# A change to a kernel

A Trainium2 kernel in raw Bass. Each change is traced through the code before it is run; then its result is given, and at the end why.

## The inputs

The reference program's inputs, by name, type and shape:

~~~text
x: float32 [1250, 1024]
src: int32 [21250]
dst: int32 [21250]
edge_weight: float32 [21250]
L0_gnn_bias: float32 [1024]
L1_gnn_rms_w: float32 [1024]
L1_gnn_W_down: float32 [1024, 256]
L1_gnn_Wl: float32 [256, 256]
L1_gnn_Wr: float32 [256, 256]
L1_gnn_att: float32 [4, 64]
L1_gnn_W_up: float32 [256, 1024]
L2_gnn_W: float32 [1024, 1024]
L2_gnn_b: float32 [1024]
L3_gnn_W_self0: float32 [1024, 1024]
L3_gnn_W_neigh0: float32 [1024, 1024]
L3_gnn_b0: float32 [1024]
L3_gnn_W_self1: float32 [1024, 1024]
L3_gnn_W_neigh1: float32 [1024, 1024]
L3_gnn_b1: float32 [1024]
~~~

## The kernel

This version passes the check below. Parts that the changes do not touch are left out, as marked.

~~~python
from contextlib import ExitStack
import concourse.bass as bass
from concourse import mybir
DT = mybir.dt
F32, F32R, BF16, I32 = DT.float32, DT.float32r, DT.bfloat16, DT.int32
ALU = mybir.AluOpType
ACT = mybir.ActivationFunctionType
AX = mybir.AxisListType
P = 128
NODES, EDGES = 1250, 21250
FEAT, HID, HEADS = 1024, 256, 4
HEAD_DIM = HID // HEADS
BLOCKS = -(-NODES // P)
ROWS = BLOCKS * P
KB = FEAT // P
HALF = 512
# ... lines 17 to 33 left out
class Memory:
    def __init__(self, nc, ctx, stage):
        self.nc, self.ctx, self.stage, self.named = nc, ctx, stage, []
    def sb(self, name, shape, dtype=F32):
        return self.ctx.enter_context(self.nc.sbuf_tensor(f"{self.stage}_{name}", shape, dtype))
    def ps(self, name, shape):
        return self.ctx.enter_context(self.nc.psum_tensor(f"{self.stage}_{name}", shape, F32))
# ... lines 41 to 43 left out
    def sems(self, name, n=2):
        return [self.sem(f"{name}{i}") for i in range(n)]
# ... lines 46 to 52 left out
def setup(nc, io, g):
    with ExitStack() as ctx:
# ... lines 55 to 61 left out
        last = m.sb("last", [P, BLOCKS])
# ... lines 63 to 74 left out
        loaded, made, ident_step = (m.sem(n) for n in "loaded made ident_step".split())
        found_ready, found_turned, most_ready, most_turned = (
            m.sem(n) for n in "found_ready found_turned most_ready most_turned".split())
        block = m.block()
        @block.sync
        def _(sp):
            for (_, dram, _), tile in zip(groups, dst_rows):
                sp.dma_start(tile[:, :], dram).then_inc(loaded, 16)
            sp.dma_start(dst_i[:, :], io["dst_cols"]).then_inc(loaded, 16)
            sp.dma_start(src_i[:, :], io["src_cols"]).then_inc(loaded, 16)
            sp.dma_start(g["weight"][:, :], io["weight_cols"]).then_inc(loaded, 16)
# ... lines 86 to 181 left out
def build_graph(nc, g, wt_hi, wt_lo):
    SLOTS = 2
    with ExitStack() as ctx:
# ... lines 185 to 196 left out
        hot_ready = m.sems("hot_ready")
        hot_free = m.sems("hot_free")
# ... lines 199 to 202 left out
        turned = m.sem("turned")
# ... lines 204 to 209 left out
        def _(sp):
            sp.sem_inc(turn_stored, 16)
# ... lines 212 to 254 left out
        def _(act):
            act.sem_inc(turn_out, 1)
            with act.Fori(0, BLOCKS) as j:
# ... lines 258 to 260 left out
                nc.scalar.activation(counts[:, :], count_ps[:, 0:ROWS], ACT.Copy,
                                     accum_out=g["degree"][:, bass.ds(j, 1)]).then_inc(counts_out, 1)
                act.wait_ge(turned, c)
                act.wait_ge(turn_stored, c16)
                nc.scalar.activation(counts_t[:, :, :], turn_ps[:, 0:ROWS].rearrange("p (b n) -> p b n", n=P),
                                     ACT.Copy).then_inc(turn_out, 1)
        @block.tensor
        def _(pe):
            pe.wait_ge(zeroed, 1)
            for u in range(SLOTS):
                pe.sem_inc(hot_free[u], 1)
            done = pe.alloc_register("build_pe")
            pe.reg_mov(done, 1)
            for j0, j1, with_weight in PARTS:
                with pe.Fori(j0, j1) as j:
# ... lines 276 to 283 left out
                    with pe.Fori(first, end) as i:
                        c = pe.snap(done)
                        for u in range(SLOTS):
                            pe.wait_ge(hot_ready[u], c)
                            for a, w in WIDTHS:
                                last = nc.tensor.matmul(count_ps[:, a:a + w], dst_hot[:, u, :],
                                                        src_hot[:, u, a:a + w], start=False, stop=False,
                                                        skip_group_check=True)
                            if with_weight:
                                for part in (dst_whi, dst_wlo):
                                    for a in (0, HALF):
                                        last = nc.tensor.matmul(weight_ps[:, a:a + HALF], part[:, u, :],
                                                                src_hot[:, u, a:a + HALF], start=False,
                                                                stop=False, skip_group_check=True)
                            last.then_inc(hot_free[u], 1)
                        pe.reg_add(done, done, 1)
                    c = pe.snap(j + 1)
                    for a, w in WIDTHS:
                        last = nc.tensor.matmul(count_ps[:, a:a + w], zero[:, 0:P], zero[:, 0:w], start=False,
                                                stop=True, skip_group_check=True)
                    last.then_inc(summed, 1)
                    pe.wait_ge(counts_out, c)
                    pe.wait_ge(turn_out, c)
                    for b in range(BLOCKS):
                        last = nc.tensor.transpose(turn_ps[:, b * P:(b + 1) * P],
                                                   counts[:, b * P:(b + 1) * P], g["ident"][:, :])
                    last.then_inc(turned, 1)
                    if with_weight:
                        pe.wait_ge(weight_out, c)
def skewed(engine, early, late):
    early(0, 0, 1)
    with engine.Fori(0, BLOCKS // 2 - 1) as i:
        n = engine.snap(i + 1)
        more = engine.snap(i + 2)
        early(i * 2 + 1, 1, n)
        late(i * 2, 0, n)
        early(i * 2 + 2, 0, more)
        late(i * 2 + 1, 1, n)
    early(BLOCKS - 1, 1, BLOCKS // 2)
    late(BLOCKS - 2, 0, BLOCKS // 2)
    late(BLOCKS - 1, 1, BLOCKS // 2)
def plain(engine, step):
    with engine.Fori(0, BLOCKS // 2) as i:
        n = engine.snap(i + 1)
        step(i * 2, 0, n)
        step(i * 2 + 1, 1, n)
def times16(engine, n):
    return 16 * n if isinstance(n, int) else engine.snap(n * 16)
def plus(engine, n, k):
    return n + k if isinstance(n, int) else engine.snap(n + k)
def rows(dram, tile):
    return dram[bass.ds(tile * P, P), :]
# ... lines 336 to 341 stand in the diff
        self.loads.append((dram, tiles, ready, free))
        return tiles, ready, free
    def store(self, name, dram):
        tiles = self.m.sb(name, [P, 2, FEAT])
# ... lines 346 to 352 stand in the diff
        def load(tile, u, n):
            for dram, tiles, ready, free in self.loads:
                sp.wait_ge(free[u], n)
                dst = tiles[:, u]
                if len(dst.shape) == 3:
                    dst = dst.rearrange("p b n -> p (b n)")
                sp.dma_start(dst.bitcast(F32), rows(dram, tile)).then_inc(ready[u], 16)
        def store(tile, u, n):
            sp.wait_ge(ready_out[u], n)
# ... lines 362 to 367 stand in the diff
            for u in range(2):
                load(i * 2 + u, u, n)
                store(i * 2 - 2 + u, u, before)
        for u in range(2):
            store(BLOCKS - 2 + u, u, BLOCKS // 2)
# ... lines 373 to 414 stand in the diff
        self.stats = m.sb("ln_stats", [P, 2, 6])
        self.mean_var = m.sb("ln_mean_var", [P, 2])
        self.rstd = m.sb("ln_rstd", [P, 1])
        self.var_ready, self.std_ready = m.sem("ln_var_ready"), m.sem("ln_std_ready")
    def root(self, act, nc, g, n):
# ... lines 420 to 422 left out
    def program(self, dve, nc, out, x, n):
        for h in range(2):
            nc.vector.bn_stats(self.stats[:, h, :], x[:, h * HALF:(h + 1) * HALF])
        dve.drain()
        nc.vector.bn_aggr(self.mean_var[:, :], self.stats[:, :, :]).then_inc(self.var_ready, 1)
        dve.wait_ge(self.std_ready, n)
        nc.vector.reciprocal(self.rstd[:, :], self.rstd[:, :])
        dve.drain()
        return nc.vector.tensor_scalar(out, x, self.mean_var[:, 0:1], self.rstd[:, :], ALU.subtract,
                                       ALU.mult)
# ... lines 433 to 442 stand in the diff
        xt_lo = m.sb("xt_lo", [P, 2, KB, P], F32R)
        norm = Norm(m) if weight_parts else None
        xt_ps = [m.ps(f"xt_ps{u}", [P, KB * P]) for u in range(2)]
# ... lines 446 to 451 stand in the diff
        y_ps_free = m.sems("y_ps_free")
        hi_kept = m.sems("hi_kept")
        block = m.block()
# ... lines 455 to 467 stand in the diff
                    last = nc.tensor.transpose(xt_ps[u][:, k * P:(k + 1) * P], x[:, u, k * P:(k + 1) * P],
                                               g["ident"][:, :])
                last.then_inc(turned[u], 1)
# ... lines 471 to 486 stand in the diff
            def keep(tile, u, n):
                early(tile, u, n)
                nc.scalar.activation(parts_out[0][:, bass.ds(tile, 1), :], x[:, u, :], ACT.Copy)\
                    .then_inc(hi_kept[u], 1)
            if norm:
                skewed(act, early, lambda tile, u, n: norm.root(act, nc, g, plus(act, tile, 1)))
            else:
# ... lines 494 to 525 stand in the diff
                    dve.drain()
                    dve.sem_inc(y_ready[u], 1)
            skewed(dve, early, late)
def graph_stage(nc, g, name, parts, y_d, weight_d, scale, kind, added_d=None, bias_d=None, x_d=None):
    with ExitStack() as ctx:
        m = Memory(nc, ctx, name)
        w = WeightSplit(m, "w", weight_d, FEAT)
        moves = Moves(m)
        counts, counts_ready, counts_free = moves.load("counts", g["counts_d"], [BLOCKS, P], F32R)
        if kind != "gcn":
            added, added_ready, added_free = moves.load("added", added_d, [FEAT])
        if kind != "hidden":
            x, x_ready, x_free = moves.load("x", x_d, [FEAT])
        y, y_ready, y_stored = moves.store("y", y_d)
        if kind == "gcn":
            bias = m.sb("bias", [P, FEAT])
            bias_ready = m.sem("bias_ready")
        mean = m.sb("mean", [P, FEAT])
        mean_hi = m.sb("mean_hi", [P, KB, P], F32R)
        mean_lo = m.sb("mean_lo", [P, KB, P], F32R)
        norm = Norm(m) if kind != "hidden" else None
        sum_ps = m.ps("sum_ps", [P, FEAT])
        turn_ps = m.ps("turn_ps", [P, KB * P])
        y_ps = [m.ps(f"y_ps{u}", [P, FEAT]) for u in range(2)]
        mean_ready = m.sem("mean_ready")
        turned = m.sem("turned")
        hi_ready = m.sem("hi_ready")
        lo_ready = m.sem("lo_ready")
        multiplied = m.sems("multiplied")
        y_ps_free = m.sems("y_ps_free")
        ready_to_relu = m.sems("ready_to_relu")
        block = m.block()
        @block.sync
# ... lines 559 to 566 stand in the diff
                whole, n16 = plus(pe, tile, 1), times16(pe, n)
                pe.wait_ge(counts_ready[u], n16)
                pe.wait_ge(mean_ready, whole)
                for a in (0, HALF):
                    terms = [(counts[:, u, k, :], part[:, k, a:a + HALF]) for part in parts
                             for k in range(BLOCKS)]
                    if kind == "gcn":
                        terms += [(g["ident_r"][:, :],
                                   part[:, bass.ds(tile, 1), a:a + HALF].rearrange("p b n -> p (b n)"))
                                  for part in parts]
                    for t, (c, r) in enumerate(terms):
                        last = nc.tensor.matmul(sum_ps[:, a:a + HALF], c, r, start=(t == 0),
                                                stop=(t == len(terms) - 1))
                last.then_inc(counts_free[u], 1)
            def turn(tile, u, n):
                whole = plus(pe, tile, 2)
                pe.wait_ge(mean_ready, whole)
                for k in range(KB):
                    last = nc.tensor.transpose(turn_ps[:, k * P:(k + 1) * P], mean[:, k * P:(k + 1) * P],
                                               g["ident"][:, :])
                last.then_inc(turned, 1)
            def multiply(tile, u, n):
# ... lines 589 to 598 stand in the diff
                turn(i * 2, 0, n)
                add_up(i * 2 + 1, 1, n)
                multiply(i * 2, 0, n)
                turn(i * 2 + 1, 1, n)
                add_up(i * 2 + 2, 0, more)
                multiply(i * 2 + 1, 1, n)
            turn(BLOCKS - 2, 0, BLOCKS // 2)
            add_up(BLOCKS - 1, 1, BLOCKS // 2)
            multiply(BLOCKS - 2, 0, BLOCKS // 2)
            turn(BLOCKS - 1, 1, BLOCKS // 2)
            multiply(BLOCKS - 1, 1, BLOCKS // 2)
        @block.scalar
        def _(act):
            w.high(act, nc)
            def take_mean(tile, u, n):
                more = plus(act, n, 1)
                done = plus(act, tile, 1)
                act.wait_ge(counts_free[u], more)
                act.wait_ge(turned, done)
                nc.scalar.activation(mean[:, :], sum_ps[:, :], ACT.Copy, scale=scale[:, bass.ds(tile, 1)])\
                    .then_inc(mean_ready, 1)
            def take_turned(tile, u, n):
                more = plus(act, tile, 2)
                act.wait_ge(turned, more)
                act.wait_ge(multiplied[1 - u], n)
                nc.scalar.activation(mean_hi[:, :, :].rearrange("p b n -> p (b n)"), turn_ps[:, :], ACT.Copy)\
                    .then_inc(hi_ready, 1)
            def root(tile):
                if norm:
                    norm.root(act, nc, g, plus(act, tile, 1))
            for u in range(2):
                act.sem_inc(counts_free[u], 1)
            act.sem_inc(turned, 1)
            act.sem_inc(multiplied[1], 1)
            take_mean(0, 0, 1)
            with act.Fori(0, BLOCKS // 2 - 1) as i:
                n = act.snap(i + 1)
                more = act.snap(i + 2)
                take_turned(i * 2, 0, n)
                take_mean(i * 2 + 1, 1, n)
                root(i * 2)
                take_turned(i * 2 + 1, 1, n)
                take_mean(i * 2 + 2, 0, more)
                root(i * 2 + 1)
            take_turned(BLOCKS - 2, 0, BLOCKS // 2)
            take_mean(BLOCKS - 1, 1, BLOCKS // 2)
            root(BLOCKS - 2)
            take_turned(BLOCKS - 1, 1, BLOCKS // 2)
            root(BLOCKS - 1)
        @block.vector
        def _(dve):
            w.low(dve, nc)
            for u in range(2):
                dve.sem_inc(y_ps_free[u], 1)
                if kind != "gcn":
                    dve.sem_inc(added_free[u], 1)
                if kind != "hidden":
                    dve.sem_inc(x_free[u], 1)
            if kind == "gcn":
                dve.wait_ge(bias_ready, 16)
            def step(tile, u, n):
                whole = dve.snap(tile + 1)
                more = dve.snap(n + u)
                n16 = times16(dve, n)
                dve.wait_ge(hi_ready, whole)
                nc.vector.tensor_tensor(mean_lo[:, :, :].rearrange("p b n -> p (b n)"), turn_ps[:, :],
                                        mean_hi[:, :, :].rearrange("p b n -> p (b n)").bitcast(F32),
# ... lines 666 to 668 left out
                if kind == "gcn":
                    dve.wait_ge(x_ready[u], n16)
                    dve.wait_ge(multiplied[u], more)
                    nc.vector.tensor_tensor(out, y_ps[u][:, :], bias[:, :], ALU.add)\
                        .then_inc(y_ps_free[u], 1)
                    dve.drain()
                    nc.vector.scalar_tensor_tensor(out=out, in0=out, scalar=0.0, in1=x[:, u, :], op0=ALU.max,
                                                   op1=ALU.add).then_inc(x_free[u], 1)
                else:
                    dve.wait_ge(added_ready[u], n16)
                    dve.wait_ge(multiplied[u], more)
                    nc.vector.tensor_tensor(out, y_ps[u][:, :], added[:, u, :], ALU.add)\
                        .then_inc(y_ps_free[u], 1)
                    dve.drain()
                    dve.sem_inc(added_free[u], 1)
# ... lines 684 to 687 left out
                    nc.vector.tensor_tensor(out, out, x[:, u, :], ALU.add).then_inc(x_free[u], 1)
                dve.drain()
                norm.program(dve, nc, out, out, whole).then_inc(y_ready[u], 1)
            plain(dve, step)
def project_stage(nc, g, x_d, rms_d, down_d, left_d, right_d, xl_d, xr):
    with ExitStack() as ctx:
        m = Memory(nc, ctx, "project")
        rms_w = m.sb("rms_w", [P, KB])
        w = WeightSplit(m, "down", down_d, HID, scale=rms_w)
        KH = HID // P
        left = WeightSplit(m, "left", left_d, HID, blocks=KH)
        right = WeightSplit(m, "right", right_d, HID, blocks=KH)
        x = m.sb("x", [P, 2, FEAT])
        square = m.sb("square", [P, FEAT])
        rms = m.sb("rms", [P, 2])
        down = m.sb("down", [P, HID])
        xl = m.sb("xl", [P, 2, HID])
        xt_hi = m.sb("xt_hi", [P, KB, P], F32R)
        xt_lo = m.sb("xt_lo", [P, KB, P], F32R)
        dt_hi = m.sb("dt_hi", [P, KH, P], F32R)
        dt_lo = m.sb("dt_lo", [P, KH, P], F32R)
        xt_ps = m.ps("xt_ps", [P, KB * P])
        down_ps = m.ps("down_ps", [P, HID])
        dt_ps = m.ps("dt_ps", [P, HID])
        xl_ps = m.ps("xl_ps", [P, HID])
        xr_ps = m.ps("xr_ps", [P, HID])
        names = "rms_ready turned squared hi_ready lo_ready multiplied down_ready down_turned dt_hi_ready " \
                "dt_lo_ready xl_whole xl_ready xr_ready"
        s = {n: m.sem(n) for n in names.split()}
        x_ready = m.sems("x_ready")
        xl_stored = m.sems("xl_stored")
        block = m.block()
        @block.sync
        def _(sp):
            sp.dma_start(rms_w[:, :], rms_d).then_inc(s["rms_ready"], 16)
            for u in range(2):
                sp.sem_inc(xl_stored[u], 16)
                sp.dma_start(x[:, u, :], rows(x_d, u)).then_inc(x_ready[u], 16)
            w.load(sp)
            left.load(sp)
            right.load(sp)
# ... lines 729 to 731 left out
            with sp.Fori(0, BLOCKS // 2 - 1) as i:
                for u in range(2):
                    store(i * 2 + u, u)
                    sp.dma_start(x[:, u, :], rows(x_d, i * 2 + 2 + u)).then_inc(x_ready[u], 16)
            for u in range(2):
                store(BLOCKS - 2 + u, u)
            for u in range(2):
# ... lines 739 to 746 stand in the diff
                for k in range(KB):
                    last = nc.tensor.transpose(xt_ps[:, k * P:(k + 1) * P], x[:, u, k * P:(k + 1) * P],
# ... lines 749 to 755 stand in the diff
                                               g["ident"][:, :])
# ... lines 757 to 764 stand in the diff
        def _(act):
            act.wait_ge(s["rms_ready"], 16)
            for split in (w, left, right):
                split.high(act, nc)
            def step(tile, u, n):
                c = act.snap(tile + 1)
                act.wait_ge(x_ready[u], times16(act, n))
                act.wait_ge(s["turned"], c)
                nc.scalar.activation(xt_hi[:, :, :].rearrange("p b n -> p (b n)"), xt_ps[:, :], ACT.Copy)\
# ... lines 774 to 776 left out
                nc.scalar.activation(rms[:, 1:2], rms[:, 0:1], ACT.Sqrt, scale=1.0 / FEAT,
                                     bias=g["rms_eps"][:, :]).then_inc(s["squared"], 1)
                act.wait_ge(s["down_turned"], c)
                nc.scalar.activation(dt_hi[:, :, :].rearrange("p b n -> p (b n)"), dt_ps[:, :], ACT.Copy)\
                    .then_inc(s["dt_hi_ready"], 1)
                act.wait_ge(s["xl_whole"], c)
                act.wait_ge(xl_stored[u], times16(act, n))
                nc.scalar.activation(xl[:, u, :], xl_ps[:, :], ACT.Copy).then_inc(s["xl_ready"], 1)
            plain(act, step)
        @block.vector
        def _(dve):
            dve.sem_inc(s["xr_ready"], 1)
            for split in (w, left, right):
                split.low(dve, nc)
            def step(tile, u, n):
                c = dve.snap(tile + 1)
                dve.wait_ge(s["hi_ready"], c)
                nc.vector.tensor_tensor(xt_lo[:, :, :].rearrange("p b n -> p (b n)"), xt_ps[:, :],
                                        xt_hi[:, :, :].rearrange("p b n -> p (b n)").bitcast(F32),
# ... lines 796 to 799 left out
                dve.wait_ge(s["multiplied"], c)
                nc.vector.tensor_scalar(down[:, :], down_ps[:, :], rms[:, 1:2], None, ALU.mult)\
                    .then_inc(s["down_ready"], 1)
                dve.wait_ge(s["dt_hi_ready"], c)
                nc.vector.tensor_tensor(dt_lo[:, :, :].rearrange("p b n -> p (b n)"), dt_ps[:, :],
                                        dt_hi[:, :, :].rearrange("p b n -> p (b n)").bitcast(F32),
                                        ALU.subtract).then_inc(s["dt_lo_ready"], 1)
                dve.wait_ge(s["xl_whole"], c)
                nc.vector.tensor_copy(xr[:, bass.ds(tile, 1), :].rearrange("p b n -> p (b n)"), xr_ps[:, :])\
                    .then_inc(s["xr_ready"], 1)
            plain(dve, step)
def attention_stage(nc, g, att_d, dst_pairs_d, xl_d, edge_xl_d, xr, mixed_d):
    KH = HID // P
    VISITS = BLOCKS * (QUADS + 1)
    with ExitStack() as ctx:
        m = Memory(nc, ctx, "attention")
        att = m.sb("att", [P, KH])
        ones = m.sb("ones", [P, P])
        att_wide = m.sb("att_wide", [P, HEADS, P], F32R)
        att_cols = m.sb("att_cols", [P, KH, HEADS])
        dst_all = m.sb("dst_all", [P, (PAIRS + BLOCKS) * PAIR], I32)
        xr_hi = m.sb("xr_hi", [P, HID], F32R)
        xr_lo = m.sb("xr_lo", [P, HID], F32R)
        node_max = m.sb("node_max", [P, BLOCKS, HEADS])
        tile_max = m.sb("tile_max", [P, HEADS])
        zero = m.sb("zero", [P, HID + HEADS])
        inverse = m.sb("inverse", [P, HEADS])
        mixed = m.sb("mixed", [P, HID])
        index = m.sb("index", [P, BATCH_TILES], I32)
        fetched = [m.sb(f"fetched{k}", [P, HID]) for k in range(BATCH_TILES)]
# ... lines 830 to 832 left out
        got = slots("got", [P, 2, HID])
        hot_t = slots("hot_t", [P, PAIR], F32R)
        mask = slots("mask", [P, PAIR], BF16)
        scaled = slots("scaled", [P, KH * PAIR])
        bent = slots("bent", [P, KH * PAIR])
        bent_r = slots("bent_r", [P, KH * PAIR], F32R)
        back = slots("back", [P, 2, HID])
# ... lines 840 to 842 left out
        weighted = slots("weighted", [P, 2, HID + HEADS])
        message_ps = [m.ps(f"message_ps{s}", [P, KH, PAIR]) for s in range(2)]
        spread_ps = [m.ps(f"spread_ps{s}", [P, HEADS, PAIR]) for s in range(2)]
        small_ps = m.ps("small_ps", [P, 2, HEADS])
        mix_ps = m.ps("mix_ps", [P, HID + HEADS])
        score_ps = [small_ps[:, :, :], mix_ps[:, 0:2 * HEADS].rearrange("p (u h) -> p u h", h=HEADS)]
        max_ps = [spread_ps[s][:, 0, 0:2 * HEADS].rearrange("p (u h) -> p u h", h=HEADS) for s in range(2)]
        a = {n: m.sems(f"a_{n}") for n in
             "got_ready hot_ready mask_ready message_ready scaled_ready bent_ready bent_r_ready spread_ready "
             "maxed score_kept".split()}
        b = {n: m.sems(f"b_{n}") for n in
             "back_ready hot_max_ready max_spread shift_ready exp_ready pool_weighted dve_weighted "
             "mixed_in".split()}
        gathered = g["gathered"]
        edges_stored, index_ready = m.sems("edges_stored", BATCH_TILES), m.sem("index_ready")
        loaded, zeroed, wide_ready, xr_ready = (m.sem(n) for n in "loaded zeroed wide_ready xr_ready".split())
        block_mixed, block_out, mixed_stored, maxima_whole, scores_whole, passed, batches_passed = (
            m.sem(n) for n in "block_mixed block_out mixed_stored maxima_whole scores_whole passed batches_passed".split())
# ... lines 861 to 897 left out
        def hot_by_edge(dve, tiles, free, ready):
            def make(s, pair, j, n):
                dve.wait_ge(free[s], n)
                nc.vector.tensor_scalar(tiles[s][:, :], dst_all[:, bass.ds(pair * PAIR, PAIR)],
                                        g["node"][:, bass.ds(j, 1)], None, ALU.is_equal)\
                    .then_inc(ready[s], 1)
# ... lines 904 to 915 left out
        def _(sp):
            sp.dma_start(att[:, :], att_d).then_inc(loaded, 16)
            sp.dma_start(dst_all[:, :], dst_pairs_d.partition_broadcast(P)).then_inc(loaded, 16)
            sp.sem_inc(mixed_stored, 16)
            def load_pair(tiles, s, pair, ready):
                sp.dma_start(tiles[s][:, :, :], edge_xl_d[bass.ds(pair * PAIR, PAIR), :]
                             .rearrange("(u p) n -> p u n", p=P)).then_inc(ready[s], 16)
            def load(j, s, pair, n, loops, following):
                if loops:
                    sp.wait_ge(a["message_ready"][s], n)
                    sp.dma_start(got[s][:, 0, :], rows(xl_d, j)).then_inc(a["got_ready"][s], 16)
                    return
                sp.wait_ge(a["message_ready"][s], n)
                load_pair(got, s, pair, a["got_ready"])
            def store_batches(j):
# ... lines 931 to 940 left out
                sp.sem_inc(batches_passed, 1)
# ... lines 942 to 956 left out
        def _(pool):
# ... lines 958 to 961 left out
            with pool.Fori(0, stores_of(pool, BLOCKS - 1)[1]) as t:
                before16 = pool.snap(t * 16)
                copied = [pool.snap(t * BATCH_TILES + k + 1) for k in range(BATCH_TILES)]
                for k in range(BATCH_TILES):
                    pool.wait_ge(edges_stored[k], before16)
                    pool.sem_inc(passed, 1)
# ... lines 968 to 970 left out
                    pool.sem_inc(passed, 1)
# ... lines 972 to 974 left out
            def weigh(j, s, n):
                more, n16 = plus(pool, n, 1), times16(pool, n)
                pool.wait_ge(b["exp_ready"][s], more)
# ... lines 978 to 981 left out
        def _(dve):
# ... lines 983 to 991 left out
            for s in range(2):
                nc.vector.memset(back[s][:, :, :], 0.0)
                for sem in (a["maxed"], a["bent_ready"], b["shift_ready"]):
                    dve.sem_inc(sem[s], 1)
            dve.sem_inc(block_out, 1)
            dve.drain()
            dve.sem_inc(wide_ready, 1)
# ... lines 999 to 1020 left out
            dve.sem_inc(maxima_whole, 1)
            ahead_max = hot_by_edge(dve, hot_max, b["max_spread"], b["hot_max_ready"])
            def shift_and_weigh(j, s, pair, n, loops, following):
                more, n16 = dve.snap(n + 1), times16(dve, n)
                ahead_max(j, s, pair, n, loops, following)
                dve.wait_ge(b["exp_ready"][s], n)
                dve.wait_ge(b["max_spread"][s], more)
# ... lines 1028 to 1036 left out
                dve.wait_ge(b["exp_ready"][s], more)
# ... lines 1038 to 1054 left out
        def _(act):
            for s in range(2):
                for sem in (a["mask_ready"], a["score_kept"], b["exp_ready"]):
                    act.sem_inc(sem[s], 1)
            def bend(j, s, pair, n, loops, following):
                more = act.snap(n + 1)
                act.wait_ge(a["message_ready"][s], more)
                nc.scalar.activation(scaled[s][:, :], message_ps[s][:, :, :].rearrange("p k e -> p (k e)"),
                                     ACT.Copy, scale=SLOPE).then_inc(a["scaled_ready"][s], 1)
# ... lines 1064 to 1066 left out
                act.wait_ge(a["bent_ready"][s], more)
# ... lines 1068 to 1075 left out
            act.sem_inc(scores_whole, 1)
            def exponentials(j, s, pair, n, loops, following):
                more = act.snap(n + 1)
                act.wait_ge(b["mixed_in"][s], n)
                act.wait_ge(b["shift_ready"][s], more)
# ... lines 1081 to 1084 left out
        def _(pe):
            for s in range(2):
                for sem in (a["message_ready"], a["spread_ready"], b["max_spread"], b["mixed_in"]):
                    pe.sem_inc(sem[s], 1)
            pe.wait_ge(wide_ready, HEADS + 1)
            def messages(j, s, pair, n, loops, following):
                blocks, n16 = pe.snap(j + 1), times16(pe, n)
# ... lines 1092 to 1095 left out
                pe.wait_ge(xr_ready, blocks)
                for u in range(1 if loops else 2):
                    for k in range(KH):
# ... lines 1099 to 1102 left out
                for k in range(KH):
                    for part in (xr_hi, xr_lo):
                        last = nc.tensor.matmul(message_ps[s][:, k, :], part[:, k * P:(k + 1) * P],
                                                hot_t[s][:, :], start=False,
                                                stop=(k == KH - 1 and part is xr_lo),
                                                skip_group_check=True)
                last.then_inc(a["message_ready"][s], 1)
            def score(j, s, n):
                more = pe.snap(n + 1)
                pe.wait_ge(a["maxed"][s], n)
                pe.wait_ge(a["score_kept"][s], n)
                pe.wait_ge(a["mask_ready"][s], more)
# ... lines 1115 to 1119 left out
                for u in range(2):
                    for k in range(KH):
                        nc.tensor.matmul(score_ps[s][:, u, :],
                                         bent[s][:, k * PAIR + u * P:k * PAIR + (u + 1) * P],
                                         att_cols[:, k, :], start=(u == 0 and k == 0),
                                         stop=(u == 1 and k == KH - 1), skip_group_check=True)
                for h in range(HEADS):
                    k = h * HEAD_DIM // P
                    last = nc.tensor.matmul(spread_ps[s][:, h, :], att_wide[:, h, :],
                                            bent_r[s][:, k * PAIR:(k + 1) * PAIR], start=False,
                                            stop=(h % 2 == 1), skip_group_check=True)
                last.then_inc(a["spread_ready"][s], 1)
            visits(pe, early=messages, late=score)
# ... lines 1133 to 1138 left out
            def maxima(j, s, pair, n, loops, following):
# ... lines 1140 to 1142 left out
                for u in range(2):
                    last = nc.tensor.matmul(max_ps[s][:, u, :], hot_max[s][:, u * P:(u + 1) * P],
                                            node_max[:, bass.ds(j, 1), :].rearrange("p b h -> p (b h)"),
                                            start=(u == 0), stop=(u == 1), skip_group_check=True)
                last.then_inc(b["max_spread"][s], 1)
            def mix(j, s, n):
                pe.wait_ge(b["pool_weighted"][s], n)
                pe.wait_ge(b["dve_weighted"][s], n)
                for u in range(2):
                    last = nc.tensor.matmul(mix_ps[:, :], hot[s][:, u, :], weighted[s][:, u, :],
                                            start=False, stop=False, skip_group_check=True)
                last.then_inc(b["mixed_in"][s], 1)
# ... lines 1155 to 1157 left out
            visits(pe, early=maxima, late=mix, begin=begin, finish=finish)
def attention_out_stage(nc, g, mixed_d, up_d, x_d, y_d, parts):
    KH = HID // P
    with ExitStack() as ctx:
        m = Memory(nc, ctx, "attention_out")
        w = WeightSplit(m, "up", up_d, FEAT, blocks=KH)
        moves = Moves(m)
        x, x_ready, x_free = moves.load("x", x_d, [FEAT])
        mixed, mixed_ready, mixed_free = moves.load("mixed", mixed_d, [HID])
        y, y_ready, y_stored = moves.store("y", y_d)
        mt_hi = m.sb("mt_hi", [P, 2, KH, P], F32R)
        mt_lo = m.sb("mt_lo", [P, 2, KH, P], F32R)
        norm = Norm(m)
        mt_ps = [m.ps(f"mt_ps{u}", [P, HID]) for u in range(2)]
        y_ps = [m.ps(f"y_ps{u}", [P, FEAT]) for u in range(2)]
        hi_ready = m.sems("hi_ready")
        lo_ready = m.sems("lo_ready")
        multiplied = m.sems("multiplied")
        y_ps_free = m.sems("y_ps_free")
        part_ready = m.sems("part_ready")
# ... lines 1178 to 1191 stand in the diff
                    last = nc.tensor.transpose(mt_ps[u][:, k * P:(k + 1) * P],
                                               mixed[:, u, k * P:(k + 1) * P], g["ident"][:, :])
                last.then_inc(mixed_free[u], 1)
# ... lines 1195 to 1201 stand in the diff
        def _(act):
            w.high(act, nc)
            def early(tile, u, n):
                act.wait_ge(mixed_free[u], plus(act, n, 1))
                act.wait_ge(multiplied[u], n)
                nc.scalar.activation(mt_hi[:, u].rearrange("p b n -> p (b n)"), mt_ps[u][:, :], ACT.Copy)\
                    .then_inc(hi_ready[u], 1)
            def late(tile, u, n):
                norm.root(act, nc, g, plus(act, tile, 1))
                act.wait_ge(y_ready[u], n)
                nc.scalar.activation(parts[0][:, bass.ds(tile, 1), :].rearrange("p b n -> p (b n)"),
                                     y[:, u, :], ACT.Copy, scale=g["root"][:, bass.ds(tile, 1)])\
                    .then_inc(part_ready[u], 1)
            skewed(act, early, late)
        @block.vector
        def _(dve):
            w.low(dve, nc)
            for u in range(2):
                dve.sem_inc(y_ps_free[u], 1)
                dve.sem_inc(x_free[u], 1)
            def early(tile, u, n):
                dve.wait_ge(hi_ready[u], n)
                nc.vector.tensor_tensor(mt_lo[:, u].rearrange("p b n -> p (b n)"), mt_ps[u][:, :],
                                        mt_hi[:, u].rearrange("p b n -> p (b n)").bitcast(F32),
                                        ALU.subtract).then_inc(lo_ready[u], 1)
            def late(tile, u, n):
                more = plus(dve, n, 1)
                n16 = times16(dve, n)
                out = y[:, u, :]
                dve.wait_ge(y_stored[u], n16)
                dve.wait_ge(x_ready[u], n16)
                dve.wait_ge(multiplied[u], more)
                nc.vector.tensor_tensor(out, y_ps[u][:, :], x[:, u, :], ALU.add)\
                    .then_inc(y_ps_free[u], 1)
                dve.drain()
                dve.sem_inc(x_free[u], 1)
                norm.program(dve, nc, out, out, plus(dve, tile, 1)).then_inc(y_ready[u], 1)
                dve.drain()
                dve.wait_ge(part_ready[u], n)
                nc.vector.scalar_tensor_tensor(
                    out=parts[1][:, bass.ds(tile, 1), :].rearrange("p b n -> p (b n)"), in0=out,
                    scalar=g["root"][:, bass.ds(tile, 1)],
                    in1=parts[0][:, bass.ds(tile, 1), :].rearrange("p b n -> p (b n)").bitcast(F32),
                    op0=ALU.mult, op1=ALU.subtract)
                dve.drain()
            skewed(dve, early, late)
# ... lines 1248 to 1263 left out
def graph_layers(nc, io, out):
    def dram(name, shape):
        return nc.dram_tensor(name, shape, F32, kind="Internal").ap()
    x1_d, x2_d, x3_d = (dram(f"x{n}_d", [ROWS, FEAT]) for n in (1, 2, 3))
    self_d, hidden_d = dram("self_d", [ROWS, FEAT]), dram("hidden_d", [ROWS, FEAT])
    xl_d, mixed_d = dram("xl_d", [ROWS, HID]), dram("mixed_d", [ROWS, HID])
    edge_xl_d = dram("edge_xl_d", [STORED * P, HID])
    with ExitStack() as ctx:
        m = Memory(nc, ctx, "all")
        g = {
# ... lines 1274 to 1282 left out
            "counts_d": dram("counts_d", [ROWS, BLOCKS * P]),
            "gathered": m.sems("gathered", BATCH_TILES),
        }
        with ExitStack() as edges:
            m = Memory(nc, edges, "edges")
            g |= {
# ... lines 1289 to 1293 left out
                "weight": m.sb("weight", [P, TILES]),
# ... lines 1295 to 1301 left out
            with ExitStack() as inner:
                m = Memory(nc, inner, "first")
                wt = [m.sb(f"wt_{x}", [P, KB, FEAT], F32R) for x in ("hi", "lo")]
                build_graph(nc, g, *wt)
                degree_stage(nc, g)
                dense_stage(nc, g, "first", io["x"], x1_d, io["L0_gnn_bias"], weight_parts=wt)
            with ExitStack() as inner:
                xr = Memory(nc, inner, "heads").sb("xr", [P, BLOCKS, HID])
# ... lines 1310 to 1313 left out
        parts = [m.sb(f"parts_{x}", [P, BLOCKS, FEAT], F32R) for x in ("hi", "lo")]
        attention_out_stage(nc, g, mixed_d, io["L1_gnn_W_up"], x1_d, x2_d, parts)
        graph_stage(nc, g, "gcn", parts, x3_d, io["L2_gnn_W"], g["root"], "gcn", bias_d=io["L2_gnn_b"],
                    x_d=x2_d)
        dense_stage(nc, g, "self0", x3_d, self_d, io["L3_gnn_b0"], weight_d=io["L3_gnn_W_self0"],
# ... lines 1319 to 1362 left out
~~~

## The check

Each version is built for the chip and then run in the instruction-level simulator with its race detector on. The run must end, and the outputs must be finite and agree with the reference within bounds. A version can fail by a data race, a semaphore race, a deadlock, NaN or inf, wrong values, a read of memory that it has not written, or a refusal by the build. The simulator fills memory that was never written with NaN and refuses most reads of bytes that still belong to an earlier tile. The race detector takes semaphore waits and drains, with what follows from them, as order. Queue order serves between TensorE's matmuls and transposes, except in the row-tile case below; on another engine it does not order a compute instruction's write after an earlier compute instruction's read, whatever the distance. It also counts as data races, when nothing orders them, two engines on one PSUM bank and 32-partition quadrant, reads included; two matmuls from different row tiles of one tiling mode into one bank and quadrant; and two Pool instructions in which different Q7 cores both read or both write the same 16 partitions, the cores being counted from each operand's start partition. A wait on an engine's compute instruction covers its earlier compute instructions. Most reads of SBUF or PSUM bytes last written under another tensor's name are refused, padding included.

## Change 1, to the kernel above

~~~diff
--- before.py
+++ after.py
@@ -336,6 +336,8 @@
 class Moves:
     def __init__(self, m):
         self.m, self.loads, self.store_of = m, [], None
+    def free_when(self, tiles, free):
+        self.loads = [(d, t, ready, free if t is tiles else f) for d, t, ready, f in self.loads]
     def load(self, name, dram, shape, dtype=F32):
         tiles = self.m.sb(name, [P, 2] + shape, dtype)
         ready, free = self.m.sems(f"{name}_ready"), self.m.sems(f"{name}_free")
@@ -346,7 +348,7 @@
         ready, stored = self.m.sems(f"{name}_ready"), self.m.sems(f"{name}_stored")
         self.store_of = (dram, tiles, ready, stored)
         return tiles, ready, stored
-    def program(self, sp):
+    def program(self, sp, weight):
         dram_out, out, ready_out, stored = self.store_of
         for u in range(2):
             sp.sem_inc(stored[u], 16)
@@ -362,6 +364,7 @@
             sp.dma_start(rows(dram_out, tile), out[:, u, :]).then_inc(stored[u], 16)
         load(0, 0, 1)
         load(1, 1, 1)
+        weight.load(sp)
         with sp.Fori(1, BLOCKS // 2) as i:
             n = sp.snap(i + 1)
             before = sp.snap(i)
@@ -373,42 +376,56 @@
         for u in range(2):
             sp.wait_ge(stored[u], 16 * (BLOCKS // 2 + 1))
 class WeightSplit:
+    SLOTS = 3
     def __init__(self, m, name, dram, width, blocks=KB, scale=None):
         self.dram, self.width, self.blocks, self.scale = dram, width, blocks, scale
         self.hi = m.sb(f"{name}_hi", [P, blocks, width], F32R)
         self.lo = m.sb(f"{name}_lo", [P, blocks, width], F32R)
-        self.raw = m.sb(f"{name}_raw", [P, 2, width])
-        self.raw_ready = m.sems(f"{name}_raw_ready")
+        self.raw = m.sb(f"{name}_raw", [P, self.SLOTS, width])
+        self.raw_ready = m.sems(f"{name}_raw_ready", self.SLOTS)
         self.raw_free = m.sem(f"{name}_raw_free")
         self.hi_ready = m.sem(f"{name}_hi_ready")
     def load(self, sp):
         for k in range(self.blocks):
-            if k >= 2:
-                sp.wait_ge(self.raw_free, k - 1)
-            sp.dma_start(self.raw[:, k % 2, :], self.dram[k * P:(k + 1) * P, :])\
-                .then_inc(self.raw_ready[k % 2], 16)
+            if k >= self.SLOTS:
+                sp.wait_ge(self.raw_free, k - self.SLOTS + 1)
+            sp.dma_start(self.raw[:, k % self.SLOTS, :], self.dram[k * P:(k + 1) * P, :])\
+                .then_inc(self.raw_ready[k % self.SLOTS], 16)
     def high(self, act, nc):
         for k in range(self.blocks):
-            act.wait_ge(self.raw_ready[k % 2], 16 * (k // 2 + 1))
+            act.wait_ge(self.raw_ready[k % self.SLOTS], 16 * (k // self.SLOTS + 1))
             scale = 1.0 if self.scale is None else self.scale[:, k:k + 1]
-            nc.scalar.activation(self.hi[:, k, :], self.raw[:, k % 2, :], ACT.Copy, scale=scale)\
+            nc.scalar.activation(self.hi[:, k, :], self.raw[:, k % self.SLOTS, :], ACT.Copy, scale=scale)\
                 .then_inc(self.hi_ready, 1)
     def low(self, dve, nc):
         for k in range(self.blocks):
             dve.wait_ge(self.hi_ready, k + 1)
             scale = 1.0 if self.scale is None else self.scale[:, k:k + 1]
-            nc.vector.scalar_tensor_tensor(out=self.lo[:, k, :], in0=self.raw[:, k % 2, :], scalar=scale,
+            nc.vector.scalar_tensor_tensor(out=self.lo[:, k, :], in0=self.raw[:, k % self.SLOTS, :], scalar=scale,
                                            in1=self.hi[:, k, :].bitcast(F32), op0=ALU.mult,
                                            op1=ALU.subtract).then_inc(self.raw_free, 1)
-    def wait(self, pe):
-        pe.wait_ge(self.raw_free, self.blocks)
-def product(nc, out, hi, lo, w_hi, w_lo, blocks=KB, width=FEAT):
+    def wait(self, pe, k):
+        pe.wait_ge(self.raw_free, k + 1)
+class MadeWeight:
+    def __init__(self, hi, lo):
+        self.hi, self.lo, self.blocks = hi, lo, KB
+    def load(self, sp):
+        pass
+    def high(self, act, nc):
+        pass
+    def low(self, dve, nc):
+        pass
+    def wait(self, pe, k):
+        pass
+def product(nc, out, hi, lo, split, width=FEAT):
     step = min(width, HALF)
-    for a in range(0, width, step):
-        terms = [(x, w, k) for k in range(blocks) for x, w in ((hi, w_hi), (hi, w_lo), (lo, w_hi))]
-        for t, (x, w, k) in enumerate(terms):
-            last = nc.tensor.matmul(out[:, a:a + step], x[:, k, :], w[:, k, a:a + step], start=(t == 0),
-                                    stop=(t == len(terms) - 1))
+    for k in range(split.blocks):
+        split.wait(nc.tensor, k)
+        for t, (x, w) in enumerate(((hi, split.hi), (hi, split.lo), (lo, split.hi))):
+            for a in range(0, width, step):
+                last = nc.tensor.matmul(out[:, a:a + step], x[:, k, :], w[:, k, a:a + step],
+                                        start=(k == 0 and t == 0),
+                                        stop=(k == split.blocks - 1 and t == 2))
     return last
 class Norm:
     def __init__(self, m):
@@ -433,10 +450,11 @@
 def dense_stage(nc, g, name, x_d, y_d, bias_d, weight_d=None, weight_parts=None, parts_out=None):
     with ExitStack() as ctx:
         m = Memory(nc, ctx, name)
-        w = WeightSplit(m, "w", weight_d, FEAT) if weight_parts is None else None
-        w_hi, w_lo = (w.hi, w.lo) if w else weight_parts
+        w = MadeWeight(*weight_parts) if weight_parts else WeightSplit(m, "w", weight_d, FEAT)
         moves = Moves(m)
         x, x_ready, x_free = moves.load("x", x_d, [FEAT])
+        if weight_parts:
+            added, added_ready, added_free = moves.load("added", x_d, [FEAT])
         y, y_ready, y_stored = moves.store("y", y_d)
         bias = m.sb("bias", [P, FEAT])
         xt_hi = m.sb("xt_hi", [P, 2, KB, P], F32R)
@@ -446,6 +464,8 @@
         y_ps = [m.ps(f"y_ps{u}", [P, FEAT]) for u in range(2)]
         bias_ready = m.sem("bias_ready")
         turned = m.sems("turned")
+        if weight_parts:
+            moves.free_when(x, turned)
         hi_ready = m.sems("hi_ready")
         lo_ready = m.sems("lo_ready")
         multiplied = m.sems("multiplied")
@@ -455,13 +475,12 @@
         @block.sync
         def _(sp):
             sp.dma_start(bias[:, :], bias_d.partition_broadcast(P)).then_inc(bias_ready, 16)
-            if w:
-                w.load(sp)
-            moves.program(sp)
+            moves.program(sp, w)
         @block.tensor
         def _(pe):
             for u in range(2):
                 pe.sem_inc(multiplied[u], 1)
+                pe.sem_inc(turned[u], 1)
             def turn(tile, u, n):
                 pe.wait_ge(x_ready[u], times16(pe, n))
                 for k in range(KB):
@@ -471,16 +490,13 @@
             def multiply(tile, u, n):
                 pe.wait_ge(lo_ready[u], n)
                 pe.wait_ge(y_ps_free[u], n)
-                product(nc, y_ps[u], xt_hi[:, u], xt_lo[:, u], w_hi, w_lo).then_inc(multiplied[u], 1)
-            if w:
-                w.wait(pe)
+                product(nc, y_ps[u], xt_hi[:, u], xt_lo[:, u], w).then_inc(multiplied[u], 1)
             skewed(pe, turn, multiply)
         @block.scalar
         def _(act):
-            if w:
-                w.high(act, nc)
+            w.high(act, nc)
             def early(tile, u, n):
-                act.wait_ge(turned[u], n)
+                act.wait_ge(turned[u], plus(act, n, 1))
                 act.wait_ge(multiplied[u], n)
                 nc.scalar.activation(xt_hi[:, u].rearrange("p b n -> p (b n)"), xt_ps[u][:, :], ACT.Copy)\
                     .then_inc(hi_ready[u], 1)
@@ -494,32 +510,32 @@
                 plain(act, keep if parts_out else early)
         @block.vector
         def _(dve):
-            if w:
-                w.low(dve, nc)
+            w.low(dve, nc)
             for u in range(2):
                 dve.sem_inc(y_ps_free[u], 1)
-                dve.sem_inc(x_free[u], 1)
+                dve.sem_inc(added_free[u] if norm else x_free[u], 1)
             dve.wait_ge(bias_ready, 16)
             def early(tile, u, n):
                 dve.wait_ge(hi_ready[u], n)
                 nc.vector.tensor_tensor(xt_lo[:, u].rearrange("p b n -> p (b n)"), xt_ps[u][:, :],
                                         xt_hi[:, u].rearrange("p b n -> p (b n)").bitcast(F32),
                                         ALU.subtract).then_inc(lo_ready[u], 1)
-            def late(tile, u, n):
-                more, whole = plus(dve, n, 1), plus(dve, tile, 1)
                 if parts_out:
                     dve.wait_ge(hi_kept[u], n)
                     nc.vector.tensor_tensor(parts_out[1][:, bass.ds(tile, 1), :], x[:, u, :],
                                             parts_out[0][:, bass.ds(tile, 1), :].bitcast(F32), ALU.subtract)\
                         .then_inc(x_free[u], 1)
+            def late(tile, u, n):
+                more, whole = plus(dve, n, 1), plus(dve, tile, 1)
                 dve.wait_ge(y_stored[u], times16(dve, n))
                 dve.wait_ge(multiplied[u], more)
                 nc.vector.tensor_tensor(y[:, u, :], y_ps[u][:, :], bias[:, :], ALU.add)\
                     .then_inc(y_ps_free[u], 1)
                 if norm:
                     dve.drain()
-                    nc.vector.tensor_tensor(y[:, u, :], y[:, u, :], x[:, u, :], ALU.add)\
-                        .then_inc(x_free[u], 1)
+                    dve.wait_ge(added_ready[u], times16(dve, n))
+                    nc.vector.tensor_tensor(y[:, u, :], y[:, u, :], added[:, u, :], ALU.add)\
+                        .then_inc(added_free[u], 1)
                     dve.drain()
                     norm.program(dve, nc, y[:, u, :], y[:, u, :], whole).then_inc(y_ready[u], 1)
                 else:
@@ -559,8 +575,7 @@
         def _(sp):
             if kind == "gcn":
                 sp.dma_start(bias[:, :], bias_d.partition_broadcast(P)).then_inc(bias_ready, 16)
-            w.load(sp)
-            moves.program(sp)
+            moves.program(sp, w)
         @block.tensor
         def _(pe):
             def add_up(tile, u, n):
@@ -589,10 +604,9 @@
                 whole = plus(pe, tile, 1)
                 pe.wait_ge(lo_ready, whole)
                 pe.wait_ge(y_ps_free[u], n)
-                product(nc, y_ps[u], mean_hi, mean_lo, w.hi, w.lo).then_inc(multiplied[u], 1)
+                product(nc, y_ps[u], mean_hi, mean_lo, w).then_inc(multiplied[u], 1)
             pe.sem_inc(mean_ready, 1)
             add_up(0, 0, 1)
-            w.wait(pe)
             with pe.Fori(0, BLOCKS // 2 - 1) as i:
                 n = pe.snap(i + 1)
                 more = pe.snap(i + 2)
@@ -739,8 +753,6 @@
                 sp.wait_ge(xl_stored[u], 16 * (BLOCKS // 2 + 1))
         @block.tensor
         def _(pe):
-            for split in (w, left, right):
-                split.wait(pe)
             def step(tile, u, n):
                 c = pe.snap(tile + 1)
                 pe.wait_ge(x_ready[u], times16(pe, n))
@@ -749,7 +761,7 @@
                                                g["ident"][:, :])
                 last.then_inc(s["turned"], 1)
                 pe.wait_ge(s["lo_ready"], c)
-                product(nc, down_ps, xt_hi, xt_lo, w.hi, w.lo, width=HID).then_inc(s["multiplied"], 1)
+                product(nc, down_ps, xt_hi, xt_lo, w, width=HID).then_inc(s["multiplied"], 1)
                 pe.wait_ge(s["down_ready"], c)
                 for k in range(KH):
                     last = nc.tensor.transpose(dt_ps[:, k * P:(k + 1) * P], down[:, k * P:(k + 1) * P],
@@ -757,8 +769,8 @@
                 last.then_inc(s["down_turned"], 1)
                 pe.wait_ge(s["dt_lo_ready"], c)
                 pe.wait_ge(s["xr_ready"], c)
-                product(nc, xl_ps, dt_hi, dt_lo, left.hi, left.lo, blocks=KH, width=HID)
-                product(nc, xr_ps, dt_hi, dt_lo, right.hi, right.lo, blocks=KH, width=HID)\
+                product(nc, xl_ps, dt_hi, dt_lo, left, width=HID)
+                product(nc, xr_ps, dt_hi, dt_lo, right, width=HID)\
                     .then_inc(s["xl_whole"], 1)
             plain(pe, step)
         @block.scalar
@@ -1178,14 +1190,12 @@
         block = m.block()
         @block.sync
         def _(sp):
-            w.load(sp)
-            moves.program(sp)
+            moves.program(sp, w)
         @block.tensor
         def _(pe):
             for u in range(2):
                 pe.sem_inc(multiplied[u], 1)
                 pe.sem_inc(mixed_free[u], 1)
-            w.wait(pe)
             def turn(tile, u, n):
                 pe.wait_ge(mixed_ready[u], times16(pe, n))
                 for k in range(KH):
@@ -1195,7 +1205,7 @@
             def multiply(tile, u, n):
                 pe.wait_ge(lo_ready[u], n)
                 pe.wait_ge(y_ps_free[u], n)
-                product(nc, y_ps[u], mt_hi[:, u], mt_lo[:, u], w.hi, w.lo, blocks=KH)\
+                product(nc, y_ps[u], mt_hi[:, u], mt_lo[:, u], w)\
                     .then_inc(multiplied[u], 1)
             skewed(pe, turn, multiply)
         @block.scalar
~~~

### Trace

1. The hunks, with what each touches.
- `Moves.free_when`: swaps the free semaphore kept for one load.
- `Moves.program(sp, weight)`: `weight.load(sp)` now comes after `load(0, 0, 1)` and `load(1, 1, 1)`.
- `WeightSplit`: `raw` grows from 2 to 3 slots, `raw_ready` to 3 semaphores, and `wait` takes `k`. `MadeWeight` has empty methods. `product` puts k outermost, with the halves innermost.
- `dense_stage`: a second load `added` for the first stage, with x freed by `turned`; `turned` starts at 1; ACT waits for n+1; the `parts_out` subtract moves to `early`.
- `graph_stage`, `attention_out_stage`: `moves.program(sp, w)`, and no `w.wait(pe)`.
- `project_stage`: no whole-weight waits, new `product` calls.

2. Slot arithmetic of `WeightSplit`, blocks = 8. k=0,1,2 load slots 0,1,2 with no wait. k=3 waits `raw_free` >= 1, set by `low` at k=0, which reads slot 0. k=7 uses slot 1 and waits for 5, so block 4, also in slot 1, has been subtracted. `high` waits 16 * (k // 3 + 1): k=3 needs 32 on `raw_ready[0]`, k=7 needs 48 on `raw_ready[1]`. Slot 1 holds k=1,4,7, giving 48. The slot's next DMA follows the DVE read, and that DVE read follows the ACT read through `hi_ready`. With KH = 2 only slots 0 and 1 are used. These counts close.

3. `product`: is any accumulation group damaged by the new order? For FEAT, a=0 and a=512 lie in two different 2 KiB banks of `y_ps[u]`. Each gets `start` only at k=0, t=0, and `stop` at k=last, t=2. The Trainium skill's page on PSUM says that the first matmul clears bits only within its own bank, so the interleaved groups do not disturb each other. For HID, step = 256 and there is one group. `last` is the final matmul, and matmuls complete in program order by the TensorE page. `split.wait(nc.tensor, k)` needs `raw_free` >= k+1; `low` at k increments only after `lo[:, k]` is written, and `hi[:, k]` was waited for by that instruction. Later trips find the final value still there. This closes.

4. `dense_stage` "first", BLOCKS = 10. `free_when(x, turned)` makes SP wait `turned[u]` >= n before loading x. PE starts it at 1, so load 1 goes; each `turn` adds 1, so load n+1 follows transpose n, the only reader of x in this stage now that the residual uses `added`. ACT waits n+1, hence transpose n. `xt_ps[0]` for tile 2 is written after `late(0)` in `skewed`, which waits `lo_ready[0]` >= 1, after both readers. `added_free[u]` starts at 1 from DVE, whose `w.low` is `MadeWeight.low`, a `pass`. SP in Fori i=1 waits `added_free[0]` >= 2, given by `late(0)`, which needs only the initial 16 of `y_stored` and `multiplied[0]` >= 2. No cycle here. `added` is written by its own DMA and read after `added_ready[u]` >= 16n.

5. `project_stage` does not use `Moves`. SP issues the rms and x loads, then `w.load`, `left.load`, `right.load`. The waits for weights move into the products, and raw slots are refilled as ACT and DVE run `high` and `low` with nothing needed from PE. `xr_ready` >= 1 is met by DVE's first `sem_inc`. It advances.

6. `attention_out_stage` uses a real `WeightSplit` and `Moves`. Does anything the first loads wait for depend on the weight? SP runs `moves.program(sp, w)`: it increments `stored`, then `load(0, 0, 1)`, whose first entry is x: `sp.wait_ge(free[u], n)`, i.e. `x_free[0]` >= 1. The sources of `x_free[0]` are `dve.sem_inc(x_free[u], 1)` at the start, and the one in `late`. On DVE the printed order is `w.low(dve, nc)` and only then the `for u in range(2)` loop holding that increment. `low` at k=0 does `dve.wait_ge(self.hi_ready, k + 1)`, so `hi_ready` >= 1. That comes from ACT's `high`, k=0, which waits `raw_ready[0]` >= 16. The only DMA incrementing `raw_ready[0]` is in `WeightSplit.load`, called by `weight.load(sp)` after both `load` calls on SP.

7. The cycle, written out:
- SP stops at `x_free[0]` >= 1, value 0;
- DVE stops at `hi_ready` >= 1, value 0;
- ACT stops at `raw_ready[0]` >= 16, value 0;
- PE stops at `mixed_ready[0]` >= 16, since the mixed load follows x in the same loop.
Could PE help? It increments `multiplied` and `mixed_free`, not `x_free`. Before the change, `w.load(sp)` preceded `moves.program(sp)`, so `low` could finish and the increment followed. Nothing in the diff moves the initial `sem_inc` ahead of `w.low`. The hang does not depend on timing.

8. Remaining users of `Moves`. In `graph_stage` the first load is counts, waiting `counts_free[0]` >= 1; ACT increments it only after `w.high(act, nc)`, which waits for `raw_ready[0]`. The same cycle. In `dense_stage` self0, `x_free` is incremented by DVE after `w.low`. The same again. The moved `parts_out` subtract waits `hi_kept[u]` >= n and reads x before releasing `x_free`; that order is sound by itself.

9. Space, the largest printed configuration, a graph stage that loads both x and added. Per partition: w hi and lo 65536, raw 12288, counts 10240, x, added and y 24576, mean 4096, mean_hi and mean_lo 8192, parts 81920. The sum is 206848 bytes against about 208 KiB = 212992. `Norm` adds 60 bytes, and `ident` and `ident_r` 512 each if the latter is a [P, P] 4-byte tensor, giving 207932. About 5060 bytes remain for the other long-lived tensors, whose lines 1274 to 1282 are left out. Known ones such as `degree` and `root` appear one column per block, 40 bytes each. The printed lines show no overflow.

10. Weighing. The `product` groups, slot counts and first dense stage hold. The certain fault is the circular wait of SP, DVE and ACT, reached first in `attention_out_stage` and present in the later stages too. A space refusal would come earlier but nothing printed shows it. The forecast is a deadlock.

Verdict before the run: it deadlocks (chance of passing: 2 in 100).

### Result

The version deadlocked.

~~~text
DeadlockException: Deadlock detected!
simulate(): machine quiescent with 13 timeline(s) still parked — deadlock:
  Core 0: ACT waits for SP, SP waits for DVE, DVE waits for ACT.
  The program has branches, so an instruction said to be still to come may never run.
  Core 0: ACT is stuck at I-3560 (Activation, kernel.py:398): attention_out_up_raw_ready0 (Sem134) is 0 and must be >= 16. SP I-3391 (DMACopy, kernel.py:392) would add 16, but comes 4 instructions after I-3384, where SP is stuck.
  Core 0: SP is stuck at I-3384 (DMACopy, kernel.py:361): attention_out_x_free0 (Sem127) is 0 and must be >= 1. DVE I-3637 (EventSemaphore, just before kernel.py:1234) would add 1, but comes 3 instructions after I-3633, where DVE is stuck; 2 more instructions would add to it.
  Core 0: DVE is s
~~~

## Trying a fix

Steps 6 to 8 found it: `attention_out_x_free0` at 0 holds SP I-3384, `attention_out_up_raw_ready0` at 0 holds ACT I-3560; DVE's entry is cut. Starting credits must precede `w.low` and, in `graph_stage`, `w.high`. Restoring `w.load` ahead would undo the change.

~~~diff
--- before.py
+++ after.py
@@ -511,8 +511,8 @@
         @block.vector
         def _(dve):
-            w.low(dve, nc)
             for u in range(2):
                 dve.sem_inc(y_ps_free[u], 1)
                 dve.sem_inc(added_free[u] if norm else x_free[u], 1)
+            w.low(dve, nc)
             dve.wait_ge(bias_ready, 16)
             def early(tile, u, n):
@@ -624,5 +624,4 @@
         @block.scalar
         def _(act):
-            w.high(act, nc)
             def take_mean(tile, u, n):
                 more = plus(act, n, 1)
@@ -645,4 +644,5 @@
             act.sem_inc(turned, 1)
             act.sem_inc(multiplied[1], 1)
+            w.high(act, nc)
             take_mean(0, 0, 1)
             with act.Fori(0, BLOCKS // 2 - 1) as i:
@@ -662,5 +662,4 @@
         @block.vector
         def _(dve):
-            w.low(dve, nc)
             for u in range(2):
                 dve.sem_inc(y_ps_free[u], 1)
@@ -669,4 +668,5 @@
                 if kind != "hidden":
                     dve.sem_inc(x_free[u], 1)
+            w.low(dve, nc)
             if kind == "gcn":
                 dve.wait_ge(bias_ready, 16)
@@ -1226,8 +1226,8 @@
         @block.vector
         def _(dve):
-            w.low(dve, nc)
             for u in range(2):
                 dve.sem_inc(y_ps_free[u], 1)
                 dve.sem_inc(x_free[u], 1)
+            w.low(dve, nc)
             def early(tile, u, n):
                 dve.wait_ge(hi_ready[u], n)
~~~

Every first load now finds its free count at 1, so SP reaches `weight.load`, whose refills need only ACT's `high` and DVE's `low`. The increments announce buffers not yet used, and no count or allocation changes. The failing version was already built and simulated, so space is settled. The remaining risk is a race in the later dense and graph stages, which the hang hid; the printed waits order those accesses, so a pass is likely. Chance of passing: 88 in 100.

The patched version passed the check.

The pass confirms that the ring is gone: with the credits first, every stage runs to its end; the patched version was not run on a chip. The patch cures the fault and gives up none of the change: the weight still loads behind the first tiles. No hunk was tested alone, so that each of the moves in the dense and graph stages was needed rests on the printed order. No further printed place needs the same move.

## Why change 1 failed

The deciding rule shows in the printed part of the message, which places the missing increments of `raw_ready0` and `x_free0` after the instruction where their engine is stuck: each engine's block issues in order, so an increment behind a wait cannot satisfy that wait, directly or through the other engines of a ring. DVE's own entry is cut; that it stands at `hi_ready` in `w.low` follows from the printed order and from "DVE waits for ACT". Before the change `w.load(sp)` came ahead of `moves.program(sp)`, so the split could finish and the increment followed. A chip would hang too (not run); the Trainium skill's page on debugging hangs lists unsatisfiable semaphore waits as a cause.

The trace in hindsight. The forecast was right. Steps 6 and 7 decided it. Two statements in the trace are inexact, though neither changes the forecast. Step 4 says that `late(0)` needs only `y_stored` and `multiplied[0]` before it gives `added_free[0]`, but it also waits for `added_ready[0]` >= 16, which the DMA already issued in `load(0, 0, 1)` gives. Step 8 calls the `graph_stage` ring the same cycle, but at `counts_free[0]` it closes between SP and ACT alone, without DVE. Step 8's further rings in the graph and self stages were not run, as the simulator stopped earlier; the patched version has none. Step 9's printed sums recount rightly, and the rest of its total rested on lines 1274 to 1282, left out. The failing version was built and got as far as the simulator, which settles the space doubt. The patched version's pass settles, for the simulator, the reordered `product`, the three raw slots and the `turned` release.

To carry over. When a wait, such as a load's wait for a free semaphore, is moved ahead of another instruction on its engine, find the increments that can satisfy it, the starting one included, and check that enough of them stand behind no wait that needs, even through a third engine, the instruction now issued later.
